# A change to a kernel

A Trainium2 kernel in raw Bass. Each change is traced through the code before it is run; then its result is given, and at the end why.

## The inputs

From the reference program:

~~~python
kernel_name = 'mk_seq_preln_d1_jaxref_r4_95ad8f'
~~~

The reference program's inputs, by name, type and shape:

~~~text
L0_attn_hidden_states: float32 [1, 2048, 512]
L0_attn_Wq: float32 [512, 512]
L0_attn_Wk: float32 [512, 512]
L0_attn_Wv: float32 [512, 512]
L0_attn_Wb: float32 [512, 8]
L0_attn_conv_q: float32 [512, 4]
L0_attn_conv_k: float32 [512, 4]
L0_attn_conv_v: float32 [512, 4]
L0_attn_norm_w: float32 [64]
L0_attn_Wo: float32 [512, 512]
L0_ffn_gate_w: float32 [16, 512]
L0_ffn_expert_up_w: float32 [16, 704, 512]
L0_ffn_expert_down_w: float32 [16, 512, 352]
L0_ffn_shared_up_w: float32 [1408, 512]
L0_ffn_shared_down_w: float32 [512, 704]
~~~

## The kernel

This version passes the check below. Parts that the changes do not touch are left out, as marked.

~~~python
from contextlib import ExitStack
import concourse.bass as bass
from concourse import mybir
F32 = mybir.dt.float32
I32 = mybir.dt.int32
ALU = mybir.AluOpType
ACT = mybir.ActivationFunctionType
AX = mybir.AxisListType
P = 128
T, D = 2048, 512
H, DH = 8, 64
NT = T // P
DC = D // P
HH = H // 2
TAPS = 4
HALO = TAPS - 1
E = 16
LN_EPS, L2_EPS, RMS_EPS = 1e-5, 1e-6, 1e-5
I = 352
# ... lines 20 to 22 left out
def load_expert(eng, buf, up, down, loaded):
    eng.dma_start(buf[:, 0:UPW].rearrange("p (c n) -> p c n", c=DC),
                  up.rearrange("(c p) n -> p c n", p=P)).then_inc(loaded, 16)
# ... lines 26 to 30 left out
C = 64
HB = C // 2
# ... lines 33 to 35 left out
KQ_RING, KT_RING, VH_RING, NP_RING, TT_RING, ACC_RING = 4, 7, 5, 6, 4, 6
FRONT_W = DC * D * 3 + 3 * DC * (HALO + PW) + 2 * D + 2 * DC * PW + ACC_RING * PW + DC * PW + 2 * HB * HB
# ... lines 38 to 41 left out
G, TOPG, K = 4, 2, 4
# ... lines 43 to 52 left out
FUSED = 10
# ... lines 54 to 80 left out
def local_routing(dve, link, linked, lg, z, sc, rank, sel, mx, sm, gs, grank, gsel, tri, pa, pb, s_z, s_e, s_sel, lo, n, part):
    at = slice(lo, lo + n)
    done = {0: 0, NT - TPG: 1}[lo]
# ... lines 84 to 127 left out
    if 4 <= part < 4 + ranks:
        four = slice(lo + TPG * ((part - 4) // 2), lo + TPG * ((part - 4) // 2) + TPG)
# ... lines 130 to 150 left out
def least(eng, sem, n):
    if n > 0:
        eng.wait_ge(sem, n)
def attention(nc, es, x_d, wq_d, wk_d, wv_d, wb_d, cq_d, ck_d, cv_d, nw_d, wo_d, gw_d, shu_d, shd_d, region, wsh,
# ... lines 155 to 180 left out
    LA = [carve(HB * HB) for _ in range(2)]
    assert taken[0] <= FRONT_W
    ident, causal = sb("ident", [P, P]), sb("causal", [P, C])
    zeros, nhalf = sb("zeros", [P, RW // DC]), sb("nhalf", [P, 16])
    wb, cw, nw = sb("wb", [P, DC, H]), sb("cw", [P, 3 * DC, TAPS]), sb("nw", [P, 1])
# ... lines 186 to 191 left out
    th, sk, ske, rk, rs, hb, ssq = (sb(n, [P, 2 * H]) for n in ("th", "sk", "ske", "rk", "rs", "hb", "ssq"))
    sqk = [sb(f"sqk{i}", [P, 2 * H]) for i in range(2)]
    ng = [sb(f"ng{i}", [P, 2 * H]) for i in range(4)]
    qe = [sb(f"qe{i}", [P, 2 * H]) for i in range(4)]
    vh = [sb(f"vh{i}", [P, D]) for i in range(VH_RING)]
    NP = [sb(f"NP{i}", [P, H * C]) for i in range(NP_RING)]
    TT = [sb(f"TT{i}", [P, H * C]) for i in range(TT_RING)]
    PT = [sb(f"PT{i}", [P, H * C]) for i in range(2)]
    LX, LT = route["keep"][:, 0:HB * HB], route["keep"][:, HB * HB:2 * HB * HB]
# ... lines 201 to 204 left out
    Wt = sb("Wt", [P, H * HB])
    Rs, Us, S = sb("Rs", [P, D]), sb("Us", [P, D]), sb("S", [P, HH * DH])
    osb, osq = [sb(f"osb{i}", [P, D]) for i in range(2)], sb("osq", [P, D])
    so, ro = sb("so", [P, H]), sb("ro", [P, H])
# ... lines 209 to 212 left out
    nd_d = dram("gram_blocks", (NT, 4 * H, HB * HB))
    vd_d, td_d = dram("inverse_turned", (DC, P, HB * HB)), dram("inverse_rows", (DC, P, HB * HB))
    def bank(name, n=1):
        return es.enter_context(nc.psum_tensor(name, [P, n, D], F32))
    pProj, pS, pT0, pT1, pG, pC = bank("pProj"), bank("pS"), bank("pT0"), bank("pT1"), bank("pG", 2), bank("pC", 2)
# ... lines 218 to 226 left out
    (s_st1, s_r1, s_xn, s_xTp, s_xnT, s_bp, s_th, s_proj, s_raw, s_halo, s_conv, s_silu, s_ktp, s_ktc, s_ksq, s_kss,
     s_qtp, s_qsq, s_qss, s_vtp, s_vh, s_coef, s_qe, s_G, s_N, s_Pp, s_PT, s_I, s_Wp, s_W, s_Xp, s_X, s_TT,
     s_Rp, s_R, s_Up, s_U, s_Op, s_O, s_Sp, s_S, s_osq, s_so, s_on, s_oTp, s_oT, s_yp, s_x2, s_st2, s_r2, s_x2n,
# ... lines 230 to 257 left out
    def tile_ok(t):
        return 0 <= t < NT
    def capped(t):
        return max(0, min(t, NT))
    def tok(t, c=None):
        lo = P * (t % 2) + (0 if c is None else C * c)
        return slice(lo, lo + (P if c is None else C))
    def proj_bank(g):
        return pC[:, 0, 0:PW] if g < EARLY and g % 2 else pProj[:, 0, 0:PW]
    def half(f):
        return slice(DH * f, DH * f + DH)
    def cols(n, w=DH):
        return slice(n * w, n * w + w)
    def by_head(ap):
        return ap.rearrange("p (h d) -> p h d", d=DH)
    def by_half(ap):
        return ap.rearrange("p (n f d) -> p f n d", f=2, d=DH)
    def half_major(ap):
        return ap.rearrange("p (f n d) -> p f n d", f=2, d=DH)
    def two_banks(ps, rows=slice(0, P)):
        return ps[rows, :, 0:HH * DH].rearrange("p f (n d) -> p f n d", d=DH)
    def heads_of(ap, t, w=DH):
        one = ap[:, H * (t % 2):H * (t % 2) + H]
        return one.rearrange("p (n f) -> p f n", f=2).unsqueeze(3).to_broadcast([P, 2, HH, w])
    def quads(ap):
        return ap.rearrange("p (c n) -> p c n", n=P)
    def block_rows(ap, b):
        return ap[HB * b:HB * b + HB, :].rearrange("p (g n) -> p g n", n=C)
# ... lines 286 to 291 stand in the diff
            xv = x_d.rearrange("b (t p) d -> (b t) p d", p=P)
            av, nv = acc_d.rearrange("(t p) d -> t p d", p=P), x2n_d.rearrange("(t p) d -> t p d", p=P)
            ov = out.rearrange("b (t p) d -> (b t) p d", p=P)
            rows = xs_d.rearrange("(q p) (c n) -> q p c n", p=P, c=DC)
            zeroed = [0]
            def load_x(t):
                least(sp, s_xTp, t - 1)
                sp.dma_start(xin[t % 2][:, :], xv[t]).then_inc(s_xl[t % 2], 16)
            def store_gram(t):
                sp.wait_ge(s_N, t + 1)
                for b in range(4):
                    lane = nd_d[t][H * b:H * b + H, :].rearrange("g (i k) -> i g k", k=HB)
                    sp.dma_start(lane, block_rows(NP[t % NP_RING], b)[:, :, HB * (b % 2):HB * (b % 2) + HB])\
                        .then_inc(s_no[t % 2], 16)
            def load_lanes(t):
                b = t // 4
                sp.wait_ge(s_no[t % 2], 64 * (t // 2 + 1))
                least(sp, s_I, b - 1)
                sp.dma_start(LA[b % 2][4 * H * (t % 4):4 * H * (t % 4) + 4 * H, :], nd_d[t]).then_inc(s_la[b % 2], 16)
            def store_inverse(b):
                sp.wait_ge(s_I, b + 1)
                sp.dma_start(vd_d[b][0:4 * H, :], LX[0:4 * H, :]).then_inc(s_vf, 16)
                sp.dma_start(td_d[b][0:4 * H, :], LT[0:4 * H, :]).then_inc(s_vf, 16)
            def store_others(b):
                sp.dma_start(vd_d[b][4 * H:P, :], LX[4 * H:P, :]).then_inc(s_vo, 16)
                sp.dma_start(td_d[b][4 * H:P, :], LT[4 * H:P, :]).then_inc(s_vo, 16)
            def load_inverse(t):
                least(sp, s_Up, 2 * (t - TT_RING) + 2)
                for b in range(4):
                    lanes = slice(4 * H * (t % 4) + H * b, 4 * H * (t % 4) + H * b + H)
                    at = slice(HB * (b % 2), HB * (b % 2) + HB)
                    sp.dma_start(block_rows(TT[t % TT_RING], b)[:, :, at],
                                 vd_d[t // 4][lanes, :].rearrange("g (j i) -> j g i", i=HB)).then_inc(s_tt[t % TT_RING], 16)
                    if b % 2 == 0:
                        sp.dma_start(block_rows(NP[t % NP_RING], b)[:, :, 0:HB],
                                     td_d[t // 4][lanes, :].rearrange("g (i k) -> i g k", k=HB))\
                            .then_inc(s_tt[t % TT_RING], 16)
            def load_shared_up(i):
                cols_ = slice(0, 5 * P) if i == 0 else slice(5 * P, UPCOLS)
                sp.dma_start(wsh["up"][:, :, cols_], shu_d.rearrange("(c p) n -> p c n", p=P)[:, :, cols_]).then_inc(s_wup[i], 16)
# ... lines 332 to 354 left out
            def load_late_weights():
                sp.dma_start(w3[:, 0], wq_d.rearrange("(c p) n -> p c n", p=P)).then_inc(s_w3[0], 16)
                for i in range(2):
                    sp.dma_start(nw[DH * i:DH * i + DH, :], nw_d.rearrange("(p o) -> p o", o=1)).then_inc(s_wo, 16)
                sp.dma_start(wo[:, :, :], wo_d.rearrange("(c p) n -> p c n", p=P)).then_inc(s_wo, 16)
                sp.dma_start(gw[:, :, :], gw_d.rearrange("(c p) n -> p c n", p=P)).then_inc(s_wo, 16)
            for u in range(FIRST, LAST):
                even = u % 2 == 0
                for s in range(SLOTS):
                    if s == 0:
# ... lines 365 to 371 left out
                        if tile_ok(u - 2):
                            v = u - 2
                            sp.wait_ge(s_x2, v + 1)
                            sp.dma_start(av[v], x2r[v % 2][:, :]).then_inc(s_x2s[v % 2], 16)
                    if s == 4 and not even and u > -3 and tile_ok(u + 5) and not late_gram(u):
                        store_gram(u + 5)
                    if s == 5 and not even and u > -3 and tile_ok(u + 6) and not late_gram(u):
                        load_lanes(u + 5)
                        store_gram(u + 6)
                    if s == 0 and even and u >= 0 and tile_ok(u + 5) and not late_gram(u - 1):
# ... lines 382 to 403 left out
                    if s == 2 and tile_ok(u - 2):
# ... lines 405 to 409 left out
                    if s == 3 and tile_ok(u):
# ... lines 411 to 413 left out
                    if s >= 4 and u % 4 == 3 and tile_ok(u + 1) and u + 1 > 0:
# ... lines 415 to 456 left out
        def _(pool):
# ... lines 458 to 470 left out
            for c in range(2):
                link(pool.affine_select(out=causal[cols(c, C), :], in_=causal[cols(c, C), :], compare_op=ALU.is_ge, fill=0.0,
                                        base=0, pattern=[[1, C]], channel_multiplier=-1))
# ... lines 474 to 500 left out
            def q_coefs(p):
                pool.wait_ge(s_qss, 2 * p + 2)
                least(pool, s_on, 2 * p - 6)
                pool.tensor_scalar(qe[p % 4][:, :], ssq[:, :], L2_EPS, DH * RMS_EPS, ALU.add, ALU.mult).then_inc(s_qe, 1)
            def scale_inverse(t):
                if t < FUSED:
                    pool.wait_ge(s_X, 2 * t + 2)
# ... lines 508 to 513 left out
            def o_norm(t):
# ... lines 515 to 517 left out
                link(pool.tensor_scalar(ro[:, :], so[:, :], 1.0 / DH, None, ALU.mult))
                link(pool.tensor_tensor(ro[:, :], ro[:, :], qe[t // 2 % 4][:, H * (t % 2):H * (t % 2) + H], ALU.add))
                link(pool.tensor_tensor(ro[:, :], ro[:, :], nhalf[:, 0:H], ALU.pow))
                o = by_head(osb[t % 2][:, :])
                pool.tensor_tensor(o, o, ro[:, :].unsqueeze(2).to_broadcast([P, H, DH]), ALU.mult).then_inc(s_on, 1)
# ... lines 523 to 529 left out
            for u in range(FIRST, LAST):
                even = u % 2 == 0
                for s in range(SLOTS):
                    if s == 0:
                        if tile_ok(u):
                            scale_inverse(u)
                        if tile_ok(u - 2):
# ... lines 537 to 539 left out
                    if s == 1 and tile_ok(u - 1):
# ... lines 541 to 565 left out
        def _(act):
# ... lines 567 to 570 left out
            def xnT_copy(t):
# ... lines 572 to 576 left out
                act.activation(xnT[p % 2][:, :, tok(t)], quads(pT0[:, 0, :]), ACT.Copy).then_inc(s_xnT, 1)
            def scale_v(t):
# ... lines 579 to 581 left out
                for h in range(H):
                    ins = act.activation(vh[t % VH_RING][:, cols(h)], pT0[:, 0, cols(h)], ACT.Copy,
                                         scale=sqk[t // 2 % 2][:, H * (t % 2) + h:H * (t % 2) + h + 1])
                ins.then_inc(s_vh, 1)
            def scale_blocks(t):
                act.wait_ge(s_G, t + 1)
                act.wait_ge(s_ng, t // 2 + 1)
                least(act, s_Xp, t - NP_RING + 1)
                for f in range(2):
                    for n in range(HH):
                        h = H * (t % 2) + 2 * n + f
                        ins = act.activation(NP[t % NP_RING][:, cols(HH * f + n)], pG[:, f, cols(n)], ACT.Copy,
                                             scale=ng[t // 2 % 4][:, h:h + 1])
                ins.then_inc(s_N, 1)
            def tanh(p):
                act.wait_ge(s_bp, p + 1)
                least(act, s_hb, p)
                act.activation(th[:, :], pT0[:, 0, 0:2 * H], ACT.Tanh, scale=0.5).then_inc(s_th, 1)
            def raw_copy(g):
# ... lines 601 to 607 left out
                act.activation(raw[:, at, HALO:], proj_bank(g), ACT.Copy).then_inc(s_raw, 1)
                act.activation(acc[g % ACC_RING], proj_bank(g), ACT.Copy, scale=cw[:, at, TAPS - 1:TAPS])\
# ... lines 610 to 617 left out
                    least(act, s_Op, 2 * (2 * (p - KQ_RING) + 2))
                    out = kq[p % KQ_RING][:, i % DC + (DC if i >= 2 * DC else 0), :]
                act.activation(out, acc[g % ACC_RING], ACT.Silu).then_inc(s_silu, 1)
            def k_rows(t):
                act.wait_ge(s_ktp, t + 1)
                least(act, s_Sp, 2 * (t - KT_RING) + 2)
                if t in (2, 3):
                    act.wait_ge(s_kss, t - 1)
                else:
                    least(act, s_qss, t - 1)
                act.activation(ktok[t % KT_RING][:, :], pT0[:, 0, :], ACT.Copy).then_inc(s_ktc, 1)
                act.activation(sq[t % 2][:, :], pT0[:, 0, :], ACT.Square).then_inc(s_ksq, 1)
            def q_squares(t):
                act.wait_ge(s_qtp, t + 1)
                act.wait_ge(s_kss, max(t + 1, 4) if t < 2 else t + 1)
                if t in (2, 3):
                    act.wait_ge(s_qss, t - 1)
                act.activation(sq[t % 2][:, :], pT0[:, 0, :], ACT.Square).then_inc(s_qsq, 1)
            def w_copy(t):
                act.wait_ge(s_Wp, t + 1)
# ... lines 638 to 650 stand in the diff
                r = cols(c, C)
                act.activation(Us[r, :].rearrange("p (f m) -> p f m", f=2), pC[r, :, 0:HH * DH], ACT.Copy).then_inc(s_U, 1)
            def s_copy(t, c):
                act.wait_ge(s_Sp, 2 * t + c + 1)
                act.activation(S[:, :], pS[:, 0, 0:HH * DH], ACT.Copy).then_inc(s_S, 1)
            def o_copy(t, c):
                act.wait_ge(s_Op, 2 * t + c + 1)
                least(act, s_oTp, t - 1)
                r = cols(c, C)
                act.activation(by_half(osb[t % 2][r, :]), two_banks(pC, r), ACT.Copy).then_inc(s_O, 1)
            def o_square(t):
                act.wait_ge(s_O, 2 * t + 2)
                least(act, s_so, t)
                act.activation(osq[:, :], osb[t % 2][:, :], ACT.Square).then_inc(s_osq, 1)
            def oT_copy(t):
                act.wait_ge(s_oTp, t + 1)
                least(act, s_yp, t)
                act.activation(oT[:, :, :], quads(pT1[:, 0, :]), ACT.Copy).then_inc(s_oT, 1)
            def make_x2n(t):
                act.wait_ge(s_r2, t + 1)
# ... lines 671 to 674 left out
            def x2T_copy(t):
# ... lines 676 to 678 left out
                act.activation(x2g[:, :, :], quads(pT1[:, 0, :]), ACT.Copy).then_inc(s_x2g, 1)
            def shared_silu(n):
                m = unit_rows(n % UNITS)
                if n == 0:
                    act.wait_ge(s_vtp, NT)
                least(act, s_sa, n - 1)
                act.wait_ge(s_sgp, n + 1)
                act.activation(ssg[n % 2][0:m, :], (pProj if n % UNITS else pT0)[0:m, 0, :], ACT.Silu).then_inc(s_ssg, 1)
            def exps():
                act.wait_ge(route["s_z"], 1)
                z = route["z"][:, 0:NT - TPG, :]
                act.activation(z, z, ACT.Exp).then_inc(route["s_e"], 1)
                act.activation(th[:, :], zeros[:, 0:2 * H], ACT.Silu)
            act.wait_ge(s_S0, 1)
            act.wait_ge(s_const, 5)
            act.activation(th[:, :], zeros[:, 0:2 * H], ACT.Silu)
            for u in range(FIRST, LAST):
                even = u % 2 == 0
                pk = (u + 6) // 2
                old = (u + 4) // 2
                new = (u + 7) // 2
                for s in range(SLOTS):
# ... lines 701 to 706 stand in the diff
                        raw_copy(3 * DC * ((u + 5) // 2) + SLOTS + s)
                    if u + 4 == NT - 2 and s < 2:
# ... lines 709 to 716 stand in the diff
                        make_xn(opening(u, s) + 1)
                    if opening(u, s) in (2, 3):
                        xnT_copy(opening(u, s))
                    if opening(u, s) == 9:
                        tanh(1)
                    if opening(u, s) in (10, 11):
                        k_rows(opening(u, s) - 8)
                    if opening(u, s) in (14, 15):
                        scale_v(opening(u, s) - 14)
                    if opening(u, s) in (28, 29):
                        scale_v(opening(u, s) - 26)
                    if opening(u, s) in (18, 19):
                        q_squares(opening(u, s) - 18)
                    if even and s == (4 if old == PAIRS - 1 else 1) and pair_ok(old):
                        silu(3 * DC * old + 10)
                        silu(3 * DC * old + 11)
                    if even and s in (2, 3) and old == 1:
                        q_squares(s)
                    if even and s in (3, 5) and pair_ok(pk):
                        for g in range(2):
                            silu(3 * DC * pk + s - 3 + g)
                    if not even and s in (1, 3, 5) and pair_ok((u + 5) // 2):
                        for g in range(2):
                            silu(3 * DC * ((u + 5) // 2) + 3 + s + g)
                    if even and s in (2, 3) and pair_ok(old) and 1 < old < PAIRS - 1:
                        q_squares(2 * old + s - 2)
                    if s == 5 and u + 4 == NT - 2:
                        q_squares(NT - 2)
                    if s == 0 and u + 3 == NT - 2:
                        q_squares(NT - 1)
                    if not even and pair_ok((u + 5) // 2) and s in (0, 1) and u != -3:
                        k_rows(u + 5 + s)
                    if not even and pair_ok(new) and new != 1:
                        if s in (1, 2):
                            make_xn(2 * new + s - 1)
                        if s in (3, 4):
                            xnT_copy(2 * new + s - 3)
                    if s == 0 and tile_ok(u - 1):
                        o_square(u - 1)
                    if s == 1 and tile_ok(u - 2):
                        make_x2n(u - 2)
                    if s == 2 and tile_ok(u - 2):
# ... lines 759 to 766 stand in the diff
                    if (u, s) == ROUTE_AT:
                        exps()
        @block.tensor
        def _(pe):
            def turn(bank_, src, done):
                for c in range(DC):
                    mm = pe.transpose(bank_[:, 0, cols(c, P)], src(c), ident[:, :])
                mm.then_inc(done, 1)
            def xT(t):
                p = t // 2
                pe.wait_ge(s_xn, t + 1)
                if t == 2:
                    pe.wait_ge(s_th, 1)
                elif t % 2 == 0:
                    least(pe, s_ksq, 2 * p)
                    if t == 4:
                        pe.wait_ge(s_qsq, 2)
                else:
                    pe.wait_ge(s_xnT, t)
                turn(pT0, lambda c: xin[t % 2][:, cols(c, P)], s_xTp)
            def betas(p):
# ... lines 788 to 792 left out
                for h in range(2):
                    for k in range(DC):
                        mm = pe.matmul(pT0[:, 0, H * h:H * h + H], xnT[p % 2][:, k, cols(h, P)], wb[:, k, :],
                                       start=(k == 0), stop=(k == DC - 1))
                mm.then_inc(s_bp, 1)
            def project(g):
# ... lines 799 to 805 left out
                for k in range(DC):
                    mm = pe.matmul(proj_bank(g), w3[:, w, k, cols(i % DC, P)], xnT[p % 2][:, k, :],
# ... lines 808 to 845 left out
                turn(pT0, lambda m: vT[:, m, tok(t)], s_vtp)
            def gram(t, u):
                p = t // 2
                least(pe, s_N, t)
                if t % 2 == 0 or late_gram(u - 1):
                    least(pe, s_PT, capped(u + 2))
                for n in range(HH):
                    for c in range(2):
                        for f in range(2):
                            kk = kq[p % KQ_RING][half(f), n, tok(t, c)]
                            mm = pe.matmul(pG[cols(c, C), f, cols(n)], kk, kk, start=True, stop=True)
                mm.then_inc(s_G, 1)
            def scores(t):
                p = t // 2
                least(pe, s_N, capped(t + 5 if t % 2 and not late_gram(t - 2) else t + 4))
                for n in range(HH):
                    for c in range(2):
                        for f in range(2):
                            mm = pe.matmul(pG[cols(c, C), f, cols(n)], kq[p % KQ_RING][half(f), n, tok(t, c)],
                                           kq[p % KQ_RING][half(f), DC + n, tok(t, c)], start=True, stop=True)
# ... lines 866 to 884 stand in the diff
                least(pe, s_S, 2 * t + c)
                if t == 0:
                    pe.wait_ge(s_raw, 2 * EARLY)
                least(pe, s_O, 2 * t + c - 1)
                for n in range(HH):
                    for f in range(2):
                        mm = pe.matmul(pC[cols(c, C), f, cols(n)], kq[t // 2 % KQ_RING][half(f), n, tok(t, c)],
                                       S[half(f), cols(n)], start=True, stop=True)
                mm.then_inc(s_Rp, 1)
            def hop_u(t, c):
                if t < FUSED:
                    pe.wait_ge(s_TT, t + 1)
                else:
                    pe.wait_ge(s_X, 2 * t + 2)
                pe.wait_ge(s_R, 2 * t + c + 1)
                r = cols(c, C)
                for n in range(HH):
                    for f in range(2):
                        g = HH * f + n
                        mm = pe.matmul(pC[r, f, cols(n)], TT[t % TT_RING][r, cols(g)], Rs[r, cols(g)], start=True, stop=True)
                mm.then_inc(s_Up, 1)
            def hop_o(t, c):
# ... lines 907 to 909 left out
                r = cols(c, C)
                for n in range(HH):
                    for f in range(2):
                        mm = pe.matmul(pC[r, f, cols(n)], kq[t // 2 % KQ_RING][half(f), DC + n, tok(t, c)],
                                       S[half(f), cols(n)], start=(n == 0), stop=False, skip_group_check=True)
                mm.then_inc(s_QS, 1)
                for n in range(HH):
                    for f in range(2):
                        mm = pe.matmul(pS[half(f), 0, cols(n)], ktok[t % KT_RING][r, cols(2 * n + f)],
                                       Us[r, cols(HH * f + n)], start=False, stop=False, skip_group_check=True)
                mm.then_inc(s_Sp, 1)
                for f in (c, 1 - c):
                    if f != c:
                        pe.wait_ge(s_QS, 2 * t + c + 1)
                    for n in range(HH):
                        g = HH * f + n
                        mm = pe.matmul(pC[r, f, cols(n)], PT[t % 2][r, cols(g)], Us[r, cols(g)], start=False, stop=True,
                                       skip_group_check=True)
                mm.then_inc(s_Op, 1)
            def oT_turn(t):
                pe.wait_ge(s_on, t + 1)
                least(pe, s_x2g, t)
                turn(pT1, lambda c: osb[t % 2][:, cols(c, P)], s_oTp)
            def out_proj(t):
                pe.wait_ge(s_oT, t + 1)
                if t == 0:
                    pe.wait_ge(s_wos, DC)
                for k in range(DC):
                    mm = pe.matmul(pT1[:, 0, :], oT[:, k, :], wo[:, k, :], start=(k == 0), stop=(k == DC - 1))
                mm.then_inc(s_yp, 1)
            def x2T(t):
                pe.wait_ge(s_x2n, t + 1)
                least(pe, s_lg, t)
# ... lines 943 to 949 stand in the diff
                mm.then_inc(s_lgp, 1)
            def shared_edge(n, k):
                gr = n // UNITS
                if k == 0:
                    pe.wait_ge(s_xgl[gr % 2], 16 * TPG * (gr // 2 + 1))
                    least(pe, s_sacc, TPG * gr)
                    if n == 0:
                        pe.wait_ge(s_qsq, NT)
                        pe.wait_ge(s_wup[0], 16)
                mm = pe.matmul(pT0[:, 0, :], wsh["up"][:, k, 0:P], xg[gr % 2][:, k, :], start=(k == 0), stop=(k == DC - 1))
                if k == DC - 1:
                    mm.then_inc(s_sgp, 1)
            def shared_gate(n, k):
                gr, c = divmod(n, UNITS)
                if k == 0:
                    if n == 1:
                        pe.wait_ge(s_raw, 2 * 3 * DC * PAIRS)
                    if n == 3:
                        pe.wait_ge(s_wup[1], 16)
                    least(pe, s_ssg, n)
                at = P * (2 * c - 1)
                mm = pe.matmul(pProj[:, 0, :], wsh["up"][:, k, at:at + P], xg[gr % 2][:, k, :],
# ... lines 972 to 974 left out
            def shared_up(n, k):
# ... lines 976 to 979 left out
                mm = pe.matmul(pT0[:, 0, :], wsh["up"][:, k, at:at + P], xg[gr % 2][:, k, :],
# ... lines 981 to 1012 left out
                    j = TPG * gr + 2 * two
                    if i < 2:
                        shared_down_edge(j + i)
                    elif i <= UNITS:
                        shared_down(j, i - 1)
                    else:
                        shared_down(j + 1, i - UNITS)
            pe.wait_ge(s_const, 5)
            pe.wait_ge(s_S0, 1)
            for i in range(WARM):
                mm = pe.matmul(pS[:, 0, cols(i % 2, P)], zeros[:, 0:P], zeros[:, 0:P], start=(i == 0), stop=False,
                               skip_group_check=True)
            mm.then_inc(s_zS, 1)
            for u in range(FIRST, LAST):
                even = u % 2 == 0
                pk = (u + 6) // 2
                pq = (u + 5) // 2
                old = (u + 4) // 2
                new = (u + 7) // 2
                for s in range(SLOTS):
                    if tile_ok(u) and s in (0, 3):
# ... lines 1034 to 1047 stand in the diff
                        xT(opening(u, s))
                    if opening(u, s) in (1, 9):
                        betas(opening(u, s) // 9)
                    if opening(u, s) in (10, 11):
                        kT(opening(u, s) - 8)
                    if opening(u, s) in (9, 11, 13, 15):
                        gram((opening(u, s) - 9) // 2, u)
                    if opening(u, s) in (14, 15):
                        vT_turn(opening(u, s) - 14)
# ... lines 1057 to 1064 stand in the diff
                            betas(pk)
                        if not even and pair_ok(pq) and pq != 1:
                            kT(2 * pq)
                    if s == 1:
                        if not even and pair_ok(pq) and pq != 1:
                            kT(2 * pq + 1)
                        if tile_ok(u - 3):
                            gate(u - 3)
                    if s == 2:
                        if tile_ok(u - 2):
                            x2T(u - 2)
                        if even and pair_ok(old) and 0 < old < PAIRS - 1:
                            qT(2 * old)
                        if even and old == PAIRS - 1:
                            vT_turn(2 * old)
                        if not even and pair_ok(pq) and pq >= 2 and not late_gram(u):
                            gram(2 * pq, u)
                        if late_gram(u - 1):
                            gram(u + 5, u)
                    if s == 3:
                        if tile_ok(u - 1):
                            oT_turn(u - 1)
                        if even and pair_ok(old) and 0 < old < PAIRS - 1:
                            qT(2 * old + 1)
                        if even and old == PAIRS - 1:
                            vT_turn(2 * old + 1)
                        if not even and pair_ok(new) and new != 1:
                            xT(2 * new)
                    if s == 4:
                        if tile_ok(u - 1):
                            out_proj(u - 1)
                        if even and pair_ok(old) and 0 < old < PAIRS - 1:
                            vT_turn(2 * old)
                        if not even and pair_ok(new) and new != 1:
                            xT(2 * new + 1)
# ... lines 1100 to 1107 stand in the diff
                            qT(2 * old)
                    for piece in range(FILL * fill_slot(u, s), FILL * fill_slot(u, s) + FILL):
                        if 0 <= piece < EARLY_MM:
                            shared_piece(piece)
        @block.vector
        def _(dve):
            links, convs = [0], [0]
            def link(ins):
                ins.then_inc(c_dve, 1)
                links[0] += 1
            def linked():
                dve.wait_ge(c_dve, links[0])
            def ln1_stats(p):
                least(dve, s_r1, p)
                for i in range(2):
                    dve.wait_ge(s_xl[i], 16 * (p + 1))
                    link(dve.bn_stats(st1[:, i, :], xin[i][:, :]))
                linked()
                for i in range(2):
                    dve.bn_aggr(mv1[:, i, :], st1[:, i, :]).then_inc(s_st1, 1)
# ... lines 1128 to 1145 left out
            def k_sums(t):
                dve.wait_ge(s_ksq, t + 1)
                least(dve, s_ske, t // 2)
                dve.tensor_reduce(sk[:, cols(t % 2, H)], by_head(sq[t % 2][:, :]), AX.X, ALU.add).then_inc(s_kss, 1)
# ... lines 1150 to 1160 left out
            def q_sums(t):
                dve.wait_ge(s_qsq, t + 1)
                least(dve, s_qe, t // 2)
                dve.tensor_reduce(ssq[:, cols(t % 2, H)], by_head(sq[t % 2][:, :]), AX.X, ALU.add).then_inc(s_qss, 1)
            def make_v(t):
# ... lines 1166 to 1170 left out
                dve.tensor_tensor(by_head(vh[t % VH_RING][:, :]), by_head(pT0[:, 0, :]),
                                  sqk[t // 2 % 2][:, cols(t % 2, H)].unsqueeze(2).to_broadcast([P, H, DH]), ALU.mult)\
                   .then_inc(s_vh, 1)
            def scale_gram(t):
# ... lines 1175 to 1177 left out
                dve.wait_ge(s_ng, t // 2 + 1)
                least(dve, s_Xp, t - NP_RING + 1)
                dve.tensor_tensor(half_major(NP[t % NP_RING][:, :]), two_banks(pG), heads_of(ng[t // 2 % 4], t), ALU.mult)\
                   .then_inc(s_N, 1)
            def mask_scores(t):
                dve.wait_ge(s_Pp, t + 1)
                least(dve, s_Op, 2 * t - 2)
                dve.tensor_tensor(half_major(PT[t % 2][:, :]), two_banks(pG),
                                  causal[:, :].unsqueeze(1).unsqueeze(1).to_broadcast([P, 2, HH, C]), ALU.mult)\
                   .then_inc(s_PT, 1)
            def residual(t, c):
                dve.wait_ge(s_vh, t + 1)
                least(dve, s_Up, 2 * t + c - 1)
                dve.wait_ge(s_Rp, 2 * t + c + 1)
                r = cols(c, C)
                dve.tensor_tensor(half_major(Rs[r, :]), two_banks(pC, r), by_half(vh[t % VH_RING][r, :]), ALU.subtract)\
                   .then_inc(s_R, 1)
            def scaled_x(t):
                dve.wait_ge(s_Xp, t + 1)
                dve.wait_ge(s_TT, t + 1)
# ... lines 1198 to 1204 stand in the diff
                least(dve, s_on, t)
                dve.tensor_reduce(so[:, :], by_head(osq[:, :]), AX.X, ALU.add).then_inc(s_so, 1)
            def make_x2(t):
                dve.wait_ge(s_x2l[t % 2], 16 * (t // 2 + 1))
                dve.wait_ge(s_yp, t + 1)
                dve.tensor_tensor(x2r[t % 2][:, :], x2r[t % 2][:, :], pT1[:, 0, :], ALU.add).then_inc(s_x2, 1)
                dve.wait_ge(s_x2, t + 1)
                link(dve.bn_stats(st2[:, :], x2r[t % 2][:, :]))
                linked()
                least(dve, s_r2, t)
                dve.bn_aggr(mv2[:, :], st2[:, :]).then_inc(s_st2, 1)
            def logits(t):
                dve.wait_ge(s_lgp, t + 1)
                dve.tensor_copy(lg[:, t, :], pT1[:, 0, 0:E]).then_inc(s_lg, 1)
            def seed(b, i):
                M = LA[b % 2]
                if i == 1:
                    link(dve.tensor_copy(grid(LX, 1, (264, 4)), grid(M, 32, (264, 4))))
                    return
                linked()
# ... lines 1225 to 1249 left out
            Z_PARTS = ((0, 4, 0, 16), (4, 4, 4, 12), (8, 8, 8, 8))
            T_PARTS = ((0, 8, 8), (8, 4, 12), (12, 4, 16))
            def z_mult(b, part, buf):
                c, n, lo, w = Z_PARTS[part]
                link(dve.tensor_tensor(grid(buf, 0, (16 * w, n), (w, 16), (1, w)),
                                       grid(LA[b % 2], 16 * 32 + lo, (0, n), (32, 16), (1, w)),
                                       grid(LX, 32 * c + lo, (32, n), (0, 16), (1, w)), ALU.mult))
            def z_sum(part, buf):
                c, n, lo, w = Z_PARTS[part]
# ... lines 1259 to 1357 left out
            link(dve.memset(grid(LX, 0, (33, HB)), 1.0))
            link(dve.memset(grid(LT, 0, (33, HB)), 1.0))
            linked()
            dve.wait_ge(s_const, 5)
            for u in range(FIRST, LAST):
# ... lines 1363 to 1367 left out
                for s in range(SLOTS):
                    if s in (0, 3) and tile_ok(u):
                        residual(u, s // 3)
                    if s == 0 and FUSED <= u < NT:
# ... lines 1372 to 1416 left out
                    if s == 1 and tile_ok(u - 1):
# ... lines 1418 to 1437 left out
                    if s == 1 and tile_ok(u - 3):
                        logits(u - 3)
                    if s == 1 and tile_ok(u + 1):
                        mask_scores(u + 1)
                    if s == 5 and tile_ok(u - 1) and u - 1 != NT - 7:
# ... lines 1443 to 1482 left out
    both = part(2 * TPG * E * E)
    pa, pb = both[:, 0:TPG * E * E], both[:, TPG * E * E:]
    cmp_ = part(NT, E)
    before, ones = part(P), part(P)
# ... lines 1487 to 1574 left out
def experts(nc, es, wup_d, wdn_d, xs_d, acc_d, x2n_d, xT_d, lg, pos, qslot, qexp, tiles_to, wsh, route, sh, out):
# ... lines 1576 to 1596 left out
    pG, pU = [bank(f"pG{i}") for i in range(2)], [bank(f"pU{i}") for i in range(2)]
# ... lines 1598 to 1642 left out
    with nc.Block() as block:
# ... lines 1644 to 1713 left out
        def _(act):
            def silu(n):
# ... lines 1716 to 1718 left out
                act.activation(ssg[n % 2][0:m, :], (pG if n % UNITS else pU)[n % 2][0:m, :], ACT.Silu).then_inc(s_ssg, 1)
            def up_copy(n):
                act.wait_ge(s_sup, ups_until(n))
                act.activation(ups[n % 2][:, :], pU[n % 2][:, :], ACT.Copy).then_inc(s_ups, 1)
# ... lines 1723 to 1734 left out
            def body(q, par):
# ... lines 1736 to 1745 left out
                if not end(q):
                    act.wait_ge(s_gp, q + 1)
                    wait_pos(act, s_a, q)
                    act.activation(g[:, :], pG[0][:, 0:I], ACT.Silu).then_inc(s_g, 1)
                if not first(q):
# ... lines 1751 to 1754 left out
                    act.activation(y[1 - par][:, :], pYq[:, :], ACT.Copy, scale=wq[1 - par][:, 0:1]).then_inc(s_y, 1)
# ... lines 1756 to 1827 left out
        def _(pe):
            def up(n):
# ... lines 1830 to 1833 left out
                if c == 0:
                    for k in range(DC):
                        mm = pe.matmul(pU[n % 2][:, :], wsh["up"][:, k, 0:P], xg[gr % 2][:, k, :],
# ... lines 1837 to 1839 left out
                for p, at, done in ((pG[n % 2], P * (2 * c - 1), s_sgp), (pU[n % 2], P * 2 * c, s_sup)):
                    for k in range(DC):
                        mm = pe.matmul(p[:, :], wsh["up"][:, k, at:at + P], xg[gr % 2][:, k, :],
# ... lines 1843 to 1866 left out
            def body(q, par):
                if not end(q):
# ... lines 1869 to 1872 left out
                    for k in range(DC):
                        mm = pe.matmul(pG[0][:, 0:I], xsT[par][:, k, :], w[:, bass.ds(slot, 1), 2 * I * k:2 * I * k + I],
# ... lines 1875 to 1896 left out
            for gr in range(1, NG):
                for n in range(max(EARLY_UNITS, UNITS * gr), UNITS * gr + UNITS):
                    up(n)
# ... lines 1900 to 1907 left out
def program(nc, x, wq, wk, wv, wb, cq, ck, cv, nw, wo, gw, wup, wdn, shu, shd, out):
    with ExitStack() as es:
# ... lines 1910 to 1916 left out
        wsh = {"up": region[:, 0:DC * UPCOLS].rearrange("p (c n) -> p c n", c=DC),
               "down": region[:, DC * UPCOLS:DC * UPCOLS + UNITS * D].rearrange("p (c n) -> p c n", c=UNITS)}
        keep = es.enter_context(nc.sbuf_tensor("route_keep", [P, 2 * HB * HB], F32))
# ... lines 1920 to 1935 left out
        for i, name in enumerate(("gs", "grank", "gsel")):
            lo = 4 * NT * E + NT * G * i
            route[name] = keep[:, lo:lo + NT * G].rearrange("p (t g) -> p t g", g=G)
        lo = 4 * NT * E + 3 * NT * G
        route["mx"], route["sm"] = keep[:, lo:lo + NT], keep[:, lo + NT:lo + 2 * NT]
# ... lines 1941 to 1951 left out
def kernel(**inputs):
# ... lines 1953 to 1958 left out
    up, down = np.asarray(inputs['L0_ffn_expert_up_w']), np.asarray(inputs['L0_ffn_expert_down_w'])
# ... lines 1960 to 1964 left out
    laid['up_T'] = up[:, :, turned].transpose(0, 2, 1)
# ... lines 1966 to 1977 left out
~~~

## The check

Each version is built for the chip and then run in the instruction-level simulator with its race detector on. The run must end, and the outputs must be finite and agree with the reference within bounds. A version can fail by a data race, a semaphore race, a deadlock, NaN or inf, wrong values, a read of memory that it has not written, or a refusal by the build. The simulator fills memory that was never written with NaN and refuses most reads of bytes that still belong to an earlier tile.

## Change 1, to the kernel above

~~~diff
--- before.py
+++ after.py
@@ -286,6 +286,7 @@
     def grid(buf, off, *dims):
         whole = buf[:, :] if len(buf.shape) == 2 else buf
         return bass.AP(whole.tensor, whole.offset + off, [list(whole.ap[0])] + [list(d) for d in dims])
+    pW, pX = (pG[:, f, HH * DH:HH * DH + H * HB] for f in range(2))
     with nc.Block() as block:
         @block.sync
         def _(sp):
@@ -638,13 +639,13 @@
                 least(act, s_Xp, t)
                 for c in range(2):
                     r = slice(C * c, C * c + HB)
-                    act.activation(Wt[r, :], pT1[r, 0, 0:H * HB], ACT.Copy).then_inc(s_W, 1)
+                    act.activation(Wt[r, :], pW[r, :], ACT.Copy).then_inc(s_W, 1)
             def x_copy(t):
                 act.wait_ge(s_Xp, t + 1)
                 for c in range(2):
                     r = slice(C * c, C * c + HB)
                     act.activation(TT[t % TT_RING][r, :].rearrange("p (g n) -> p g n", n=C)[:, :, HB:C],
-                                   pT1[r, 0, 0:H * HB].rearrange("p (g n) -> p g n", n=HB), ACT.Copy).then_inc(s_X, 1)
+                                   pX[r, :].rearrange("p (g n) -> p g n", n=HB), ACT.Copy).then_inc(s_X, 1)
             def u_copy(t, c):
                 act.wait_ge(s_Up, 2 * t + c + 1)
                 least(act, s_Op, 2 * t + c - 1)
@@ -701,6 +702,10 @@
                     if tile_ok(u) and s in (2, 5):
                         s_copy(u, s // 3)
                         o_copy(u, s // 3)
+                    if s == 5 and tile_ok(u + 1):
+                        w_copy(u + 1)
+                    if s == 0 and tile_ok(u) and u < FUSED:
+                        x_copy(u)
                     if even and pair_ok(pk):
                         raw_copy(3 * DC * pk + s)
                     if not even and pair_ok((u + 5) // 2) and not (u + 5 == NT - 2 and s >= 4):
@@ -709,8 +714,6 @@
                         raw_copy(3 * DC * old + SLOTS + 4 + s)
                     if tile_ok(u) and s in (1, 4):
                         u_copy(u, s // 3)
-                    if tile_ok(u) and s == 0 and u < FUSED:
-                        x_copy(u)
                     if even and s == (0 if pk else 1) and pair_ok(pk) and pk != 1:
                         tanh(pk)
                     if opening(u, s) in (1, 2):
@@ -759,8 +762,6 @@
                         x2T_copy(u - 2)
                     if s == 3 and tile_ok(u - 1):
                         oT_copy(u - 1)
-                    if s == 5 and tile_ok(u + 1):
-                        w_copy(u + 1)
                     for n in range(EARLY_UNITS):
                         if fill_slot(u, s) == event_slot(gate_end(n)):
                             shared_silu(n)
@@ -866,19 +867,19 @@
                 mm.then_inc(s_Pp, 1)
             def merge_w(t):
                 pe.wait_ge(s_tt[t % TT_RING], 96 * (t // TT_RING + 1))
-                least(pe, s_x2, t - 1)
                 for g in range(H):
                     for c in range(2):
                         lo = slice(C * c + HB, C * c + C)
-                        mm = pe.matmul(pT1[C * c:C * c + HB, 0, cols(g, HB)], NP[t % NP_RING][lo, g * C:g * C + HB],
+                        mm = pe.matmul(pW[C * c:C * c + HB, cols(g, HB)], NP[t % NP_RING][lo, g * C:g * C + HB],
                                        TT[t % TT_RING][lo, g * C + HB:g * C + C], start=True, stop=True)
                 mm.then_inc(s_Wp, 1)
             def merge_x(t):
                 pe.wait_ge(s_W, 2 * t + 2)
+                least(pe, s_X, 2 * t)
                 for g in range(H):
                     for c in range(2):
                         up = slice(C * c, C * c + HB)
-                        mm = pe.matmul(pT1[up, 0, cols(g, HB)], NP[t % NP_RING][up, g * C:g * C + HB],
+                        mm = pe.matmul(pX[up, cols(g, HB)], NP[t % NP_RING][up, g * C:g * C + HB],
                                        Wt[up, cols(g, HB)], start=True, stop=True)
                 mm.then_inc(s_Xp, 1)
             def hop_r(t, c):
@@ -943,7 +944,6 @@
                 turn(pT1, lambda c: x2n[t % 2][:, cols(c, P)], s_x2Tp)
             def gate(t):
                 pe.wait_ge(s_x2g, t + 1)
-                least(pe, s_X, 2 * capped(t + 4))
                 least(pe, s_x2, capped(t + 2))
                 for k in range(DC):
                     mm = pe.matmul(pT1[:, 0, 0:E], x2g[:, k, :], gw[:, k, :], start=(k == 0), stop=(k == DC - 1))
@@ -1034,14 +1034,18 @@
                         hop_r(u, s // 3)
                     if tile_ok(u) and s in (2, 5):
                         hop_o(u, s // 3)
-                    if s == 1 and tile_ok(u + 1):
-                        scores(u + 1)
+                    if s == 0 and tile_ok(u):
+                        merge_x(u)
+                    if s == 5 and tile_ok(u + 1):
+                        merge_w(u + 1)
                     if even and pair_ok(pk):
                         project(3 * DC * pk + s)
                     if not even and pair_ok(pq) and not (pq == PAIRS - 1 and s >= 4):
                         project(3 * DC * pq + SLOTS + s)
                     if old == PAIRS - 1 and even and s < 2:
                         project(3 * DC * old + SLOTS + 4 + s)
+                    if s == 1 and tile_ok(u + 1):
+                        scores(u + 1)
                     if tile_ok(u) and s in (1, 4):
                         hop_u(u, s // 3)
                     if opening(u, s) in (2, 3):
@@ -1057,8 +1061,6 @@
                     if opening(u, s) in (18, 19):
                         qT(opening(u, s) - 18)
                     if s == 0:
-                        if tile_ok(u):
-                            merge_x(u)
                         if u + 3 == NT - 2:
                             qT(NT - 1)
                         if even and pair_ok(pk) and pk > 1:
@@ -1100,8 +1102,6 @@
                         if not even and pair_ok(pq) and pq >= 2:
                             gram(2 * pq + (not late_gram(u)), u)
                     if s == 5:
-                        if tile_ok(u + 1):
-                            merge_w(u + 1)
                         if even and pair_ok(old) and 0 < old < PAIRS - 1:
                             vT_turn(2 * old + 1)
                         if even and old == PAIRS - 1:
@@ -1198,7 +1198,7 @@
                 for c in range(2):
                     r = slice(C * c, C * c + HB)
                     dve.tensor_tensor(half_major(TT[t % TT_RING][r, :])[:, :, :, HB:C],
-                                      pT1[r, 0, 0:H * HB].rearrange("p (f n d) -> p f n d", f=2, d=HB),
+                                      pX[r, :].rearrange("p (f n d) -> p f n d", f=2, d=HB),
                                       heads_of(ng[t // 2 % 4], t, HB)[r], ALU.mult).then_inc(s_X, 1)
             def o_sums(t):
                 dve.wait_ge(s_osq, t + 1)
~~~

### Trace

1. The diff, hunk by hunk.
- New `pW`, `pX`: columns 256:512 of `pG` banks 0 and 1 (`HH * DH` = 256, `H * HB` = 256).
- `w_copy` and `x_copy` (ACT) read `pW` and `pX` instead of `pT1`.
- ACT order: `w_copy(u+1)` and `x_copy(u)` move ahead of `raw_copy`.
- `merge_w` writes `pW` and loses `least(pe, s_x2, t - 1)`. `merge_x` writes `pX` and gains `least(pe, s_X, 2 * t)`.
- `gate` loses its `s_X` wait.
- PE order: `merge_x(u)` and `merge_w(u+1)` move ahead of `project`; `scores(u+1)` moves behind `project`.
- `scaled_x` (DVE) reads `pX`.

2. Shape and operand legality. Each view is [128, 256] fp32, ending at column 512, so each stays in one 2 KiB bank. `cols(g, HB)` for g=7 is 224:256, inside the view. Outputs start at partitions 0 and 64, as before. ACT and DVE may read PSUM, and DVE's other input is `ng` in SBUF. The generator unpacks two f values into two names. No allocation grows.

3. Do the new start=True matmuls damage partial sums in `pG`? `gram`, `scores`, `merge_w` and `merge_x` are all `start=True, stop=True`. The Trainium skill's PSUM page says that start clears bits of the bank on the written quadrants, not data. None of these groups accumulates across another's start, and columns 0:256 and 256:512 are disjoint. Closed for values.

4. Reuse of `pW` and `pX` themselves. `merge_w(t+1)` must follow `w_copy(t)`: `merge_x(t)` has already waited `s_W >= 2*t+2`. `merge_x(t)` must follow the reader of tile t-1: `least(pe, s_X, 2 * t)` covers both increments of each earlier tile. For t=0 no wait is needed; for t=10 it is `s_X >= 20`; for t=15 it is 30. Closed.

5. Are the removed `pT1` waits still needed? The remaining users of `pT1` are `oT_turn`, `out_proj`, `x2T` and `gate`. `gate(u-3)` follows `out_proj(u-2)` of the previous trip, whose reader raises `s_x2` to u-1. The kept `least(pe, s_x2, capped(t + 2))` asks u-1. `x2T(u-2)` waits `s_lg >= u-2`, covering `logits(u-3)`. `oT_turn(u-1)` waits `s_x2g >= u-1`, covering the copy of u-2. `out_proj` waits `s_oT`. Closed; the merges no longer touch that bank.

6. Now the bank that gained users. The PSUM page gives the collision rule by bank × 32-partition quadrant, disjoint columns included, and says to guard by bank. `merge_w` writes bank 0 and `merge_x` bank 1, on partitions 0:32 and 64:96. `scale_gram` and `mask_scores` read `two_banks(pG)`, all partitions of both banks. `gram` and `scores` write both banks over all partitions. So every such pair across engines needs an order.

7. Can `scores(u+1)` write bank 1 while tile u's `pX` is read? At u=6: PE s=0 runs `merge_x(6)`, then `project(3*DC*6+0)`; s=1 runs `project(...+1)`, then `scores(7)`. ACT runs `x_copy(6)` before `raw_copy(...+0)`. Both projections use `pProj`, so the second must follow the first's `raw_copy`, an ACT instruction behind `x_copy(6)`. The wait in `project` is among the left-out lines, but reuse of the one bank needs it. ACT is strict FIFO by the skill's TensorE page. That protects early tiles.

8. The last tiles. `project` runs for even u only with pk=(u+6)//2 < 8, so u <= 8; for odd u with (u+5)//2 < 8, so u <= 9; and at u=10 for s<2. From u=11 no projection is issued. `FUSED` = 10, so the reader there is DVE `scaled_x(u)`, which `raw_copy` on ACT would not order anyway.
At u=11: PE s=0 issues `merge_x(11)`, raising `s_Xp` to 12. DVE `scaled_x(11)` waits `s_Xp >= 12` and reads `pX` in bank 1. PE at s=1 reaches `scores(12)`, whose only wait is `least(pe, s_N, capped(16))`: 16, the count of all grams. It is unrelated to `s_X`.

9. Could another PE wait between them name `scaled_x(11)`? `hop_u(11, 0)` waits `s_X >= 24`, but it stands after `scores(12)`. `gate(8)` also stands after it and has lost its `s_X` wait. `qT(NT-1)` runs at s=0; its printed ACT partner waits on square sums, and its own waits are left out. In the printed lines, shared pieces wait on `s_ssg`, `s_sacc`, `s_raw`, `s_qsq` and weight or load semaphores. `hop_r(11, 1)` comes at s=3. No printed line orders `scores(12)` behind the DVE read. Both touch bank 1, partitions 0:32 and 64:96: PE write against DVE read. The same arrangement recurs for u=12, 13 and 14. Before the change the merged block lay in `pT1`, so this pair did not exist.

10. `merge_w(u+1)` against the gram reader. At u=5, s=4 PE issues `gram(11)` after `hop_u(5,1)`. Its reader scales columns 0:256 of both `pG` banks and brings `s_N` to 12. At s=5 PE runs `hop_o(5,1)`, then `merge_w(6)`, which waits only `s_tt[2] >= 96*2`. The first PE wait printed that asks `s_N >= 12` is `scores(7)` at u=6, s=1: t=7 is odd, so 7+5=12. Between them `merge_w(6)` writes bank 0 and `merge_x(6)` bank 1.

11. Does `s_tt` imply `s_N >= 12` through SP order? Tile 6 belongs to batch 1, computed from grams 4 to 7, so its data dependence stops at `s_N` 8. The load call sites are left out, so a queue position behind `store_gram(11)` cannot be excluded from print. `hop_o`'s leading waits are also left out; among the values it consumes, those from `u_copy(5,1)` and the mask of tile 5 are both independent of the scaling of gram 11. This is a second likely gap.

12. `merge_w(u+1)` against `mask_scores(u+1)`. DVE issues the mask at s=1 and `residual(u,1)` at s=3. `hop_u(u,1)` waits `s_R >= 2*u+2`, and DVE is strict FIFO. For `merge_w` this closes.

13. Deadlock from the moved merges? `merge_w(u+1)` now precedes `project` of slot 5, and `w_copy` precedes the matching `raw_copy`, a matching order on both sides. `merge_x(u)` needs `w_copy(u)`, issued one slot before. A DVE convolution of that slot ahead of the inverse could close a cycle, but the DVE schedule lines are left out. No printed cycle.

14. Weighing. Values, reuse of the two views and `pT1` close. The bank-level pairs do not: `scores(u+1)` against `scaled_x(u)` from u=11, and `merge_w`/`merge_x` against the reader of the latest gram, which comes earlier in the run. Neither has a printed wait, though hidden waits may cover the second. The forecast is a PSUM bank conflict in `pG`.

Verdict before the run: it fails with a data race (chance of passing: 36 in 100).

### Result

The version failed with a data race.

~~~text
PsumBankConflict: PSUM bank conflict (core 0): DVE READ(pG) and the earlier PE WRITE(pG) both use PSUM bank 4, partitions 0-31, and nothing orders them: the earlier instruction is PE instruction #397 and engine DVE is only synchronized with PE instructions through #382.
Prior Instruction I-3267 :  PE Matmult out=[dt.float32@pG_set+480:[[1024, 32], [1, 32]]] in=[dt.float32@TT0_set+16864:[[512, 32], [1, 32]], dt.float32@NP0_set+16832:[[512, 32], [1, 32]]] start_tensor_calc=True stop_tensor_calc=True tile_size=(32, 32) tile_position=(32, 0) 
Current Instruction I-7187 : DVE TensorTensor wait:S[ng_ready]>=3 out=[dt.float32@NP5_set:[[512, 128], [1, 512]]] in=[dt.float32@pG_set:[[1024, 128], [512, 2], [1, 256]], dt.float32@ng2_set+8:[[16, 128], [1, 2], [2, 4], [0, 64]]] op=AluOpType.mult  update:S[gram_scaled]++1
~~~

## Trying a fix

Step 10 found it: `merge_w(0)`, PE #397, writes `pW` in bank 4 after `gram(5)`, PE #382, while DVE's `scale_gram(5)` into `NP5` still has to read. `merge_w` needs that gram's `s_N`; `scores` needs `s_X`, the gap of steps 8 and 9.

~~~diff
--- before.py
+++ after.py
@@ -860,4 +860,5 @@
                 p = t // 2
                 least(pe, s_N, capped(t + 5 if t % 2 and not late_gram(t - 2) else t + 4))
+                least(pe, s_X, 2 * t)
                 for n in range(HH):
                     for c in range(2):
@@ -868,4 +869,5 @@
             def merge_w(t):
                 pe.wait_ge(s_tt[t % TT_RING], 96 * (t // TT_RING + 1))
+                least(pe, s_N, capped(t + 6 if t % 2 == 0 and not late_gram(t - 1) else t + 5))
                 for g in range(H):
                     for c in range(2):
~~~

The first wait counts every gram issued before `merge_w(t)`: six at t = 0, at most 16. It also shields `merge_x`. The second holds `scores(u+1)` until both halves of tile u have left `pX`; `hop_u` follows with a similar demand. The new risk is a cycle: should DVE place a convolution of the slot-5 projection before that scaling, `merge_w`, now ahead of `project`, would block it. The left-out schedule decides; a pass is somewhat likelier. Chance of passing: 63 in 100.

The patched version passed the check.

The run confirms both waits together on the check, and it shows that the feared cycle did not arise; the patched version was not run on a chip. The patch cures the fault. In exchange `merge_w(u+1)`, with `project` behind it, is held until the latest gram is scaled. The `s_X` wait in `scores` was not tested alone. That `gram(5)` ends at #382 is likely, not printed.

## Why change 1 failed

The rule is the Trainium skill's, on its PSUM page: guard by bank and 32-partition quadrant, not by address. Before the change the merges wrote `pT1`, which neither the gram readers nor `scores` touch.

A chip would be exposed too: the skill says a TensorE write overlapping a VectorE read there raises `PSUM_COLLISION`, and colliding reads mostly get wrong data. Whether the two overlap in time was not run.

The trace in hindsight. The forecast was right. Step 10 decided it: the same class of pair, followed for `gram(11)` and `merge_w(6)`; the reported instance comes earlier, at u=-1.

Step 14 is false in "from u=11": with `FUSED` = 10, DVE's `scaled_x(10)` is already outside the ACT chain of step 7, so that gap starts in print at u=10.

Step 12 closes by `hop_u(u,1)`, which does not exist at u=-1; there `gram(4)` waits `s_PT` >= 1, if `late_gram(-1)` is false.

Steps 7, 10, 11 and 13 lean on left-out lines. The failing run settles step 11's doubt for `merge_w(0)` only. The `scores`/`scaled_x` conflict was never reported by a run; the patched version closes it with `least(pe, s_X, 2 * t)`. Its pass also shows that, on the check, the merges can keep their early places and their columns of `pG` with both waits in place.

To carry over. When matmul outputs move into spare columns of a PSUM bank that other engines read, check each new write and each new read against every access by another engine to that bank and quadrant, including one issued for a much later tile and those of the prologue trips; disjoint columns give no protection.
